# A change to a kernel

A Trainium2 kernel in raw Bass. Each change is traced through the code before it is run; then its result is given, and at the end why.

## The inputs

The reference program's inputs, by name, type and shape:

~~~text
x: float32 [4, 512, 256]
ctx_2048: float32 [4, 1024, 512]
mask_S_fk1: float32 [512]
mask_S_fk0: float32 [512]
L0_xattn_Wq: float32 [256, 1024]
L0_xattn_Wk: float32 [512, 1024]
L0_xattn_Wv: float32 [512, 1024]
L0_xattn_Wo: float32 [1024, 256]
L0_xattn_bo: float32 [256]
L0_xattn_token_indices_A: int32 [2]
L0_xattn_token_indices_B: int32 [2]
L1_xattn_wq: float32 [256, 256]
L1_xattn_wk: float32 [512, 64]
L1_xattn_wv: float32 [512, 64]
L1_xattn_wo: float32 [256, 256]
L1_xattn_norm_w: float32 [256]
L2_xattn_Wq: float32 [256, 1024]
L2_xattn_Wk: float32 [512, 1024]
L2_xattn_Wv: float32 [512, 1024]
L2_xattn_Wo: float32 [1024, 256]
L2_xattn_bo: float32 [256]
L2_xattn_token_indices_A: int32 [2]
L2_xattn_token_indices_B: int32 [2]
L3_xattn_Wq: float32 [256, 1024]
L3_xattn_Wk: float32 [512, 1024]
L3_xattn_Wv: float32 [512, 1024]
L3_xattn_Wo: float32 [1024, 256]
L3_xattn_bo: float32 [256]
L3_xattn_token_indices_A: int32 [2]
L3_xattn_token_indices_B: int32 [2]
~~~

## The kernel

This version passes the check below.

~~~python
from contextlib import ExitStack
import concourse.bass as bass
from concourse import mybir
ALU = mybir.AluOpType
ACT = mybir.ActivationFunctionType
F32 = mybir.dt.float32
F16 = mybir.dt.float16
I32 = mybir.dt.int32
AX_X = mybir.AxisListType.X
P = 128
B, TQ, C = 4, 512, 256
TK, CT = 1024, 512
CQ, CK, KT, QT = C // P, CT // P, TK // P, TQ // P
LAYERS, PAIRS, HD, GD = 4, 8, 64, 16
PER = PAIRS * B
N = LAYERS * PER
GROUPED = 1
WIDE = (0, 2, 3)
HALF = 512
RING = 6
SUPPRESS = 20.0
EPS = 1e-5
WS = 64.0
VS = 16.0
QS = HD ** -0.5 / WS
GQS = GD ** -0.5 / WS
WQ0, WK0, WV0 = 0, CQ * P, (CQ + CK) * P
WCOLS = WV0 + CK * P
BIG = 3.0e38
NONE = 4096
N_CONST = 8
FLAG_LO, FLAG_M, FLAG_GQ, FLAG_GK, FLAG_EPS = range(5)
ADDS = KT - 1
def layer_of(p):
    return p // PER
def pair_of(p):
    return p // B
def batch_of(p):
    return p % B
def first_of_wide(p):
    return 0 <= p < N and p % PER == 0 and layer_of(p) != GROUPED
def rms_batch(s):
    b = s - (GROUPED * PER - 2)
    return b if 0 <= b < B else None
def added(kt):
    return max(kt, 1)
def bank_users():
    users = []
    for s in range(-2, N + 1):
        if 0 <= s - 1 < N:
            users += [("pvb", s - 1), ("sum", s - 1)]
        if rms_batch(s) is not None:
            users.append(("ms", rms_batch(s)))
        if 0 <= s + 1 < N:
            users += [("v0", s + 1), ("v1", s + 1)]
        if 0 <= s + 2 < N:
            users.append(("k0", s + 2))
        if 0 <= s < N:
            users.append(("pva", s))
        if 0 <= s - 1 < N:
            users += [("out0", s - 1), ("out1", s - 1)]
        if 0 <= s + 1 < N:
            users.append(("nm", s + 1))
        if 0 <= s + 2 < N:
            users.append(("k1", s + 2))
            if first_of_wide(s + 2):
                users += [("bias", 8 * WIDE.index(layer_of(s + 2)) + i) for i in range(8)]
            users.append(("q", s + 2))
    return users
def reaches(eng, sem, value):
    if value > 0:
        eng.wait_ge(sem, value)
def build(nc, a, out):
    with ExitStack() as ctx:
        def sb(name, shape, dt):
            return ctx.enter_context(nc.sbuf_tensor(name, shape, dt))
        def sem(name):
            return ctx.enter_context(nc.semaphore(name))
        x32 = sb("x32", [P, CQ, B * TQ], F32)
        xh = sb("xh", [P, CQ, B * TQ], F16)
        xl = sb("xl", [P, CQ, B * TQ], F16)
        ctx_h = sb("ctx_h", [P, B, CK, TK], F16)
        ctx_l = sb("ctx_l", [P, B, CK, TK], F16)
        w_raw = sb("w_raw", [P, WCOLS], F32)
        w_h = sb("w_h", [P, 2, WCOLS], F16)
        w_l = sb("w_l", [P, 2, WCOLS], F16)
        wo_raw = sb("wo_raw", [P, C], F32)
        wo_h = sb("wo_h", [P, C], F16)
        wo_l = sb("wo_l", [P, C], F16)
        k_h = sb("k_h", [P, 3, TK], F16)
        k_l = sb("k_l", [P, 3, TK], F16)
        q_h = sb("q_h", [P, 3, TQ], F16)
        q_l = sb("q_l", [P, 3, TQ], F16)
        ext_q = sb("ext_q", [P, 2, TQ], F16)
        ext_k = sb("ext_k", [P, 2, TK], F16)
        bias_m = sb("bias_m", [P, QT, TK], F16)
        v32 = sb("v32", [P, 2, KT, P], F32)
        pt = sb("pt", [P, RING, 2 * TQ], F32)
        acc = sb("acc", [P, 2, 2 * TQ], F32)
        o_un = sb("o_un", [P, 2, TQ], F32)
        rinv = sb("rinv", [P, TQ], F32)
        o_h = sb("o_h", [P, TQ], F16)
        o_l = sb("o_l", [P, TQ], F16)
        nmx = sb("nmx", [P, 2, QT, 2], F32)
        nm_w = sb("nm_w", [P, QT, 2, HD], F16)
        sq = sb("sq", [P, CQ, TQ], F32)
        v_rms = sb("v_rms", [P, TQ], F32)
        y_rms = sb("y_rms", [P, TQ], F32)
        iota = sb("iota_sb", [P, TK], F16)
        ident = sb("ident_sb", [P, P], F16)
        ones = sb("ones_sb", [P, HD], F32)
        mean = sb("mean_sb", [P, P], F32)
        bias_q = sb("bias_q", [P, TQ], F16)
        flags = sb("flags_sb", [P, 5], F32)
        tok_i = sb("tok_i", [P, 3, 4], I32)
        tok_f = sb("tok_f", [P, 3, 4], F32)
        tok_w = sb("tok_w", [P, 3, 4], F32)
        bo = sb("bo_sb", [P, 3 * CQ], F32)
        norm_w = sb("norm_w_sb", [P, CQ], F32)
        stage = [pt[:, 2 * i:2 * i + 2, :].rearrange("p a n -> p (a n)").rearrange("p (c k) -> p c k", c=CK)
                 for i in range(3)]
        STAGE_OF = (0, 1, 2, 0, 1, 2, 1, 2)
        LAST_IN_STAGE = (3, 6, 7)
        mask_t = sq[:, 0, :]
        t_rms = sq[:, 0, :]
        own_t = sq[:].rearrange("p c t -> p (c t)").bitcast(F16)[:, 0:TK]
        other_t = sq[:].rearrange("p c t -> p (c t)").bitcast(F16)[:, TK:2 * TK]
        ps_st = ctx.enter_context(nc.psum_tensor("ps_st", [P, 2, 2, TQ], F32))
        ps_sm = ctx.enter_context(nc.psum_tensor("ps_sm", [P, 2, HALF], F32))
        ps_j = ctx.enter_context(nc.psum_tensor("ps_j", [P, 2, HALF], F32))
        s_const = sem("s_const")
        s_x_in = [sem(f"s_x_in{b}") for b in range(B)]
        s_ctx_in = [sem(f"s_ctx_in{i}") for i in range(3)]
        s_ctx_h = sem("s_ctx_h")
        s_ctx_l = sem("s_ctx_l")
        s_w_in = sem("s_w_in")
        s_wo_in = sem("s_wo_in")
        s_w_h = sem("s_w_h")
        s_w_l = sem("s_w_l")
        s_wo_h = sem("s_wo_h")
        s_wo_l = sem("s_wo_l")
        s_init = sem("s_init")
        s_ext_k = sem("s_ext_k")
        s_dve = sem("s_dve")
        s_act = sem("s_act")
        s_pool = sem("s_pool")
        s_xs = sem("s_xs")
        s_k = sem("s_k")
        s_k_h = sem("s_k_h")
        s_k_l = sem("s_k_l")
        s_q = sem("s_q")
        s_q_h = sem("s_q_h")
        s_q_l = sem("s_q_l")
        s_v = sem("s_v")
        s_v_sb = sem("s_v_sb")
        s_max_mm = sem("s_max_mm")
        s_max = sem("s_max")
        s_nm16 = sem("s_nm16")
        s_nm = sem("s_nm")
        s_ext_q = sem("s_ext_q")
        s_st = sem("s_st")
        s_exp = sem("s_exp")
        s_acc = sem("s_acc")
        s_pva = sem("s_pva")
        s_pva_sb = sem("s_pva_sb")
        s_pvb = sem("s_pvb")
        s_o_un = sem("s_o_un")
        s_sum = sem("s_sum")
        s_sum_sb = sem("s_sum_sb")
        s_rinv = sem("s_rinv")
        s_o = sem("s_o")
        s_o_h = sem("s_o_h")
        s_o_l = sem("s_o_l")
        s_out = sem("s_out")
        s_x = sem("s_x")
        s_bias = sem("s_bias")
        s_bias_sb = sem("s_bias_sb")
        s_sq = sem("s_sq")
        s_ms = sem("s_ms")
        s_ms_sb = sem("s_ms_sb")
        s_rsqrt = sem("s_rsqrt")
        s_xn = sem("s_xn")
        s_done = sem("s_done")
        order = bank_users()
        place = {user: n for n, user in enumerate(order)}
        def bank(kind, p):
            return ps_j[:, place[kind, p] % 2, :]
        def of_batch(t, b):
            return t[:, :, b * TQ:(b + 1) * TQ]
        block = ctx.enter_context(nc.Block())
        @block.sync
        def _(sp):
            def load_ctx(n):
                b, half = n // 2, n % 2
                if n >= 3:
                    earlier = max(m for m in range(n) if STAGE_OF[m] == STAGE_OF[n])
                    sp.wait_ge(s_ctx_l, earlier + 1)
                sp.dma_start(stage[STAGE_OF[n]], a["ctx_t"].rearrange("b (c p) k -> b p c k", p=P)
                             [b, :, :, half * HALF:(half + 1) * HALF]).then_inc(s_ctx_in[STAGE_OF[n]], 16)
            def load_w(w):
                layer, q = w // PAIRS, w % PAIRS
                reaches(sp, s_w_l, w)
                for col, name, chunks in ((WK0, "wk", CK), (WQ0, "wq", CQ), (WV0, "wv", CK)):
                    sp.dma_start(
                        w_raw[:, col:col + chunks * P].rearrange("p (c n) -> p c n", n=P),
                        a[f"{name}{layer}"].rearrange("(c p) n -> p c n", p=P)[:, :, q * P:(q + 1) * P],
                    ).then_inc(s_w_in, 16)
            def load_wo(w):
                layer, q = w // PAIRS, w % PAIRS
                reaches(sp, s_wo_l, w)
                sp.dma_start(wo_raw[:], a[f"wo{layer}"][q * P:(q + 1) * P, :]).then_inc(s_wo_in, 16)
            load_ctx(0)
            for dst, name in ((flags[:], "flags"), (iota[:], "iota"), (tok_i[:], "tokens"), (mask_t, "masks"),
                              (norm_w[:], "norm_w"), (bo[:], "bo"), (ident[:], "ident")):
                sp.dma_start(dst, a[name]).then_inc(s_const, 16)
            load_w(0)
            load_ctx(1)
            for b in range(B):
                if b == 1:
                    load_ctx(2)
                sp.dma_start(of_batch(x32, b), of_batch(a["x_t"].rearrange("(c p) t -> p c t", p=P), b)
                             ).then_inc(s_x_in[b], 16)
            for n in range(3, 6):
                load_ctx(n)
            load_w(1)
            load_wo(0)
            load_ctx(6)
            load_ctx(7)
            for w in range(1, N // B):
                if w + 1 < N // B:
                    load_w(w + 1)
                load_wo(w)
            for b in range(B):
                sp.wait_ge(s_x, 2 * (N - B + b) + 2)
                sp.dma_start(of_batch(out.rearrange("(c p) t -> p c t", p=P), b), of_batch(x32, b)
                             ).then_inc(s_done, 16)
            sp.wait_ge(s_done, 16 * B)
        @block.gpsimd
        def _(pool):
            G = nc.gpsimd
            chain = [0]
            def link(ins):
                chain[0] += 1
                ins.then_inc(s_pool, 1)
                pool.wait_ge(s_pool, chain[0])
            def split_x(layer, b):
                if layer == 0:
                    pool.wait_ge(s_x_in[b], 16)
                    pool.wait_ge(s_const, 16 * (N_CONST - 1))
                else:
                    done = PER * (layer - 1) + PER - B + b
                    pool.wait_ge(s_x, 2 * done + 2)
                    pool.wait_ge(s_q, done + 1)
                if layer == GROUPED:
                    pool.wait_ge(s_xn, b + 1)
                    src = sq[:]
                else:
                    src = of_batch(x32, b)
                link(G.tensor_scalar(of_batch(xh, b), src, 1.0, None, ALU.mult))
                last = G.tensor_tensor(of_batch(xl, b), src, of_batch(xh, b), ALU.subtract)
                if layer != GROUPED:
                    link(last)
                    w = WIDE.index(layer)
                    for c in range(CQ):
                        xb = x32[:, c, b * TQ:(b + 1) * TQ]
                        last = G.tensor_scalar(xb, xb, bo[:, w * CQ + c:w * CQ + c + 1], None, ALU.add)
                last.then_inc(s_xs, 1)
            def add(p, kt):
                n = KT * p + kt
                total = acc[:, p % 2, :]
                pool.wait_ge(s_exp, n + 1)
                if kt == 1:
                    reaches(pool, s_sum, p - 1)
                    first = pt[:, (n - 1) % RING, :]
                else:
                    pool.wait_ge(s_acc, ADDS * p + kt - 1)
                    first = total
                G.tensor_tensor(total, first, pt[:, n % RING, :], ALU.add).then_inc(s_acc, 1)
            def output_lo(p):
                pool.wait_ge(s_o_h, p + 1)
                reaches(pool, s_out, 2 * p)
                G.tensor_tensor(o_l[:], o_un[:, p % 2, :], o_h[:], ALU.subtract).then_inc(s_o_l, 1)
            for s in range(-2, N + 1):
                if 0 <= s + 2 < N and (s + 2) % PER < B and layer_of(s + 2) != GROUPED:
                    split_x(layer_of(s + 2), batch_of(s + 2))
                if 0 <= s < N:
                    for kt in range(1, 4):
                        add(s, kt)
                if 0 <= s - 1:
                    output_lo(s - 1)
                if rms_batch(s) is not None:
                    split_x(GROUPED, rms_batch(s))
                if 0 <= s < N:
                    for kt in range(4, KT):
                        add(s, kt)
        @block.tensor
        def _(pe):
            MM = nc.tensor.matmul
            filled = [0]
            def take(kind, p):
                n = filled[0]
                assert order[n] == (kind, p), (order[n], kind, p)
                filled[0] += 1
                if n >= 2:
                    before, m = order[n - 2]
                    if before == "pvb":
                        pe.wait_ge(s_o_un, m + 1)
                    elif before == "sum":
                        pe.wait_ge(s_sum_sb, m + 1)
                    elif before == "ms":
                        pe.wait_ge(s_ms_sb, m + 1)
                    elif before in ("v0", "v1"):
                        pe.wait_ge(s_v_sb, 2 * m + 1 + int(before[1]))
                    elif before in ("k0", "k1"):
                        pe.wait_ge(s_k_l, 2 * m + 1 + int(before[1]))
                    elif before == "pva":
                        pe.wait_ge(s_pva_sb, m + 1)
                    elif before in ("out0", "out1"):
                        pe.wait_ge(s_x, 2 * m + 1 + int(before[3]))
                    elif before == "nm":
                        pe.wait_ge(s_ext_q, m + 1)
                    elif before == "bias":
                        pe.wait_ge(s_bias_sb, m + 1)
                    else:
                        pe.wait_ge(s_q_l, m + 1)
                return bank(kind, p)
            def products(dst, pairs):
                n = 3 * len(pairs)
                terms = [t for lh, ll, rh, rl in pairs for t in ((lh, rh), (lh, rl), (ll, rh))]
                for i, (l, r) in enumerate(terms):
                    last = MM(dst, l, r, start=i == 0, stop=i == n - 1)
                return last
            def project_k(p, half):
                b, r = batch_of(p), pair_of(p) % 2
                keys = slice(half * HALF, (half + 1) * HALF)
                pe.wait_ge(s_w_l, pair_of(p) + 1)
                pe.wait_ge(s_ctx_l, 2 * b + half + 1)
                dst = take(f"k{half}", p)
                products(dst, [(w_h[:, r, WK0 + c * P:WK0 + (c + 1) * P], w_l[:, r, WK0 + c * P:WK0 + (c + 1) * P],
                                ctx_h[:, b, c, keys], ctx_l[:, b, c, keys]) for c in range(CK)]).then_inc(s_k, 1)
            def project_q(p):
                b, r = batch_of(p), pair_of(p) % 2
                pe.wait_ge(s_xs, B * layer_of(p) + b + 1)
                dst = take("q", p)
                products(dst, [(w_h[:, r, WQ0 + c * P:WQ0 + (c + 1) * P], w_l[:, r, WQ0 + c * P:WQ0 + (c + 1) * P],
                                of_batch(xh, b)[:, c], of_batch(xl, b)[:, c]) for c in range(CQ)]).then_inc(s_q, 1)
            def project_v(p, half):
                b, r = batch_of(p), pair_of(p) % 2
                dst = take(f"v{half}", p)
                for k in range(4):
                    kt = slice((half * 4 + k) * P, (half * 4 + k + 1) * P)
                    last = products(dst[:, k * P:(k + 1) * P],
                                    [(ctx_h[:, b, c, kt], ctx_l[:, b, c, kt],
                                      w_h[:, r, WV0 + c * P:WV0 + (c + 1) * P],
                                      w_l[:, r, WV0 + c * P:WV0 + (c + 1) * P]) for c in range(CK)])
                last.then_inc(s_v, 1)
            def project_out(p, c):
                pe.wait_ge(s_o_l, p + 1)
                pe.wait_ge(s_wo_l, pair_of(p) + 1)
                dst = take(f"out{c}", p)
                cc = slice(c * P, (c + 1) * P)
                products(dst, [(wo_h[:, cc], wo_l[:, cc], o_h[:], o_l[:])]).then_inc(s_out, 1)
            def maxima(p, u):
                t, half, r = u // 2, u % 2, p % 3
                if layer_of(p) == GROUPED:
                    pe.wait_ge(s_k_l, 2 * p + 1 + half)
                    pe.wait_ge(s_q_l, p + 1)
                else:
                    pe.wait_ge(s_k_h, 2 * p + 1 + half)
                    pe.wait_ge(s_q_h, p + 1)
                reaches(pe, s_max, 8 * p + u)
                for h in range(2):
                    d = slice(h * HD, (h + 1) * HD)
                    last = MM(ps_sm[:, h, :], q_h[d, r, t * P:(t + 1) * P], k_h[d, r, half * HALF:(half + 1) * HALF],
                              start=True, stop=True)
                last.then_inc(s_max_mm, 1)
            def rows_of_maxima(p):
                pe.wait_ge(s_nm16, p + 1)
                dst = take("nm", p)
                for t in range(QT):
                    last = MM(dst[:, t * P:(t + 1) * P], nm_w[:, t].rearrange("p h n -> p (h n)"), ident[:],
                              start=True, stop=True)
                last.then_inc(s_nm, 1)
            def scores(p, i):
                r, layer = p % 3, layer_of(p)
                pe.wait_ge(s_ext_q, p + 1)
                if layer != GROUPED:
                    pe.wait_ge(s_ext_k, 1 + WIDE.index(layer))
                else:
                    pe.wait_ge(s_ext_k, 2)
                reaches(pe, s_exp, KT * p + 2 * i)
                buf = 1 if layer in (1, 2) else 0
                for j in range(4):
                    kt, rows = 2 * i + j % 2, slice(32 * j, 32 * j + 32)
                    MM(ps_st[:, j % 2, j // 2, :], ext_k[rows, buf, kt * P:(kt + 1) * P], ext_q[rows, p % 2, :],
                       start=True, stop=False)
                if i == 0:
                    pe.wait_ge(s_q_l, p + 1)
                    pe.wait_ge(s_k_l, 2 * p + 2)
                for side in range(2):
                    kt = 2 * i + side
                    keys = slice(kt * P, (kt + 1) * P)
                    terms = ((k_h, q_h),) if layer == GROUPED else ((k_h, q_h), (k_h, q_l), (k_l, q_h))
                    for k, q in terms:
                        for h in range(2):
                            d = slice(h * HD, (h + 1) * HD)
                            last = MM(ps_st[:, side, h, :], k[d, r, keys], q[d, r, :], start=False, stop=k is terms[-1][0] and q is terms[-1][1])
                    last.then_inc(s_st, 1)
            def attend(p, part):
                pe.wait_ge(s_exp, KT * p + 4 * part + 4)
                pe.wait_ge(s_v_sb, 2 * p + 1 + part)
                dst = take("pvb" if part else "pva", p)
                for k in range(4):
                    kt = part * 4 + k
                    for h in range(2):
                        last = MM(dst[h * HD:(h + 1) * HD, :], v32[:, p % 2, kt, h * HD:(h + 1) * HD],
                                  pt[:, (KT * p + kt) % RING, h * TQ:(h + 1) * TQ], start=k == 0, stop=k == 3)
                last.then_inc(s_pvb if part else s_pva, 1)
            def sums(p):
                pe.wait_ge(s_acc, ADDS * (p + 1))
                dst = take("sum", p)
                for h in range(2):
                    last = MM(dst[h * HD:(h + 1) * HD, :], ones[:], acc[:, p % 2, h * TQ:(h + 1) * TQ], start=True,
                              stop=True)
                last.then_inc(s_sum, 1)
            def mean_squares(b):
                pe.wait_ge(s_sq, b + 1)
                dst = take("ms", b)
                for c in range(CQ):
                    last = MM(dst, mean[:], sq[:, c, :], start=c == 0, stop=c == CQ - 1)
                last.then_inc(s_ms, 1)
            def bias_matrix(layer):
                w = WIDE.index(layer)
                pe.wait_ge(s_ext_k, w + 1)
                buf = 1 if layer == 2 else 0
                for t in range(QT):
                    for half in range(2):
                        dst = take("bias", 8 * w + 2 * t + half)
                        MM(dst, bias_q[0:32, t * P:(t + 1) * P], ext_k[0:32, buf, half * HALF:(half + 1) * HALF],
                           start=True, stop=True).then_inc(s_bias, 1)
            pe.wait_ge(s_const, 16 * (N_CONST - 1))
            pe.wait_ge(s_init, 1)
            for s in range(-2, N + 1):
                now, nxt, far, past = 0 <= s < N, 0 <= s + 1 < N, 0 <= s + 2 < N, 0 <= s - 1 < N
                if now:
                    scores(s, 0)
                if nxt:
                    maxima(s + 1, 0)
                if past:
                    attend(s - 1, 1)
                if nxt:
                    maxima(s + 1, 1)
                if past:
                    sums(s - 1)
                if rms_batch(s) is not None:
                    mean_squares(rms_batch(s))
                if nxt:
                    project_v(s + 1, 0)
                    maxima(s + 1, 2)
                if now:
                    scores(s, 1)
                if nxt:
                    maxima(s + 1, 3)
                    project_v(s + 1, 1)
                    maxima(s + 1, 4)
                if far:
                    project_k(s + 2, 0)
                if nxt:
                    maxima(s + 1, 5)
                if now:
                    scores(s, 2)
                if nxt:
                    maxima(s + 1, 6)
                if now:
                    attend(s, 0)
                if nxt:
                    maxima(s + 1, 7)
                if past:
                    project_out(s - 1, 0)
                    project_out(s - 1, 1)
                if now:
                    scores(s, 3)
                if nxt:
                    rows_of_maxima(s + 1)
                if far:
                    project_k(s + 2, 1)
                    if first_of_wide(s + 2):
                        bias_matrix(layer_of(s + 2))
                    project_q(s + 2)
        @block.scalar
        def _(act):
            A = nc.scalar.activation
            chain = [0]
            def link(ins):
                chain[0] += 1
                ins.then_inc(s_act, 1)
                act.wait_ge(s_act, chain[0])
            def context_hi(n):
                act.wait_ge(s_ctx_in[STAGE_OF[n]], 16 * (1 + STAGE_OF[:n].count(STAGE_OF[n])))
                keys = slice(n % 2 * HALF, (n % 2 + 1) * HALF)
                A(ctx_h[:, n // 2, :, keys], stage[STAGE_OF[n]], ACT.Copy).then_inc(s_ctx_h, 1)
            def weights_hi(w):
                r = w % 2
                act.wait_ge(s_w_in, 48 * (w + 1))
                if w >= 2:
                    gone = B * (w - 1) - 1
                    act.wait_ge(s_v, 2 * gone + 2)
                    act.wait_ge(s_k, 2 * gone + 2)
                    act.wait_ge(s_q, gone + 1)
                if w // PAIRS == GROUPED:
                    for c in range(CQ):
                        cc = slice(WQ0 + c * P, WQ0 + (c + 1) * P)
                        A(w_h[:, r, cc], w_raw[:, cc], ACT.Copy, scale=norm_w[:, c:c + 1])
                    A(w_h[:, r, WK0:], w_raw[:, WK0:], ACT.Copy, scale=WS).then_inc(s_w_h, 1)
                else:
                    A(w_h[:, r], w_raw[:], ACT.Copy, scale=WS).then_inc(s_w_h, 1)
            def wo_hi(w):
                act.wait_ge(s_wo_in, 16 * (w + 1))
                reaches(act, s_out, 2 * B * w)
                A(wo_h[:], wo_raw[:], ACT.Copy, scale=WS).then_inc(s_wo_h, 1)
            def keys_hi(p, half):
                r, keys = p % 3, slice(half * HALF, (half + 1) * HALF)
                act.wait_ge(s_k, 2 * p + 1 + half)
                reaches(act, s_st, KT * (p - 2))
                if layer_of(p) == GROUPED:
                    A(k_l[:, r, keys], bank(f"k{half}", p), ACT.Copy, scale=flags[:, FLAG_GK:FLAG_GK + 1]
                      ).then_inc(s_k_h, 1)
                else:
                    A(k_h[:, r, keys], bank(f"k{half}", p), ACT.Copy, scale=1 / WS).then_inc(s_k_h, 1)
            def queries_hi(p):
                r = p % 3
                act.wait_ge(s_q, p + 1)
                reaches(act, s_st, KT * (p - 2))
                if layer_of(p) == GROUPED:
                    A(q_l[:, r, :], bank("q", p), ACT.Copy, scale=flags[:, FLAG_GQ:FLAG_GQ + 1]).then_inc(s_q_h, 1)
                else:
                    A(q_h[:, r, :], bank("q", p), ACT.Copy, scale=QS).then_inc(s_q_h, 1)
            def values(p, half):
                act.wait_ge(s_v, 2 * p + 1 + half)
                reaches(act, s_pvb if half else s_pva, p - 1)
                A(v32[:, p % 2, half * 4:half * 4 + 4, :], bank(f"v{half}", p).rearrange("p (k d) -> p k d", k=4),
                  ACT.Copy, scale=VS / WS).then_inc(s_v_sb, 1)
            def exponentials(p, kt):
                n = KT * p + kt
                act.wait_ge(s_st, n + 1)
                if n >= RING:
                    q, k = (n - RING) // KT, (n - RING) % KT
                    act.wait_ge(s_pvb if k >= 4 else s_pva, q + 1)
                    act.wait_ge(s_acc, ADDS * q + added(k))
                else:
                    act.wait_ge(s_ctx_l, LAST_IN_STAGE[n // 2] + 1)
                A(pt[:, n % RING, :], ps_st[:, kt % 2].rearrange("p h q -> p (h q)"), ACT.Exp).then_inc(s_exp, 1)
            def sums_out(p):
                act.wait_ge(s_sum, p + 1)
                reaches(act, s_o, p)
                A(rinv[:], bank("sum", p), ACT.Copy).then_inc(s_sum_sb, 1)
            def first_half_out(p):
                act.wait_ge(s_pva, p + 1)
                reaches(act, s_o_l, p - 1)
                A(o_un[:, p % 2, :], bank("pva", p), ACT.Copy).then_inc(s_pva_sb, 1)
            def output_hi(p):
                act.wait_ge(s_o, p + 1)
                reaches(act, s_out, 2 * p)
                A(o_h[:], o_un[:, p % 2, :], ACT.Copy).then_inc(s_o_h, 1)
            def root_mean_squares(b):
                act.wait_ge(s_ms, b + 1)
                reaches(act, s_xn, b)
                A(v_rms[:], bank("ms", b), ACT.Identity, bias=flags[:, FLAG_EPS:FLAG_EPS + 1]).then_inc(s_ms_sb, 1)
                act.wait_ge(s_ms_sb, b + 1)
                link(A(y_rms[:], v_rms[:], ACT.Ln))
                A(y_rms[:], y_rms[:], ACT.Exp, scale=-0.5).then_inc(s_rsqrt, 1)
            def bias_out(layer):
                w = WIDE.index(layer)
                for t in range(QT):
                    for half in range(2):
                        n = 8 * w + 2 * t + half
                        act.wait_ge(s_bias, n + 1)
                        reaches(act, s_max, 8 * PER * layer)
                        A(bias_m[:, t, half * HALF:(half + 1) * HALF], bank("bias", n), ACT.Copy).then_inc(s_bias_sb, 1)
            act.wait_ge(s_const, 16 * (N_CONST - 1))
            act.wait_ge(s_init, 1)
            context_hi(0)
            weights_hi(0)
            for n in range(1, 4):
                context_hi(n)
            for s in range(-2, N + 1):
                now, nxt, far, past = 0 <= s < N, 0 <= s + 1 < N, 0 <= s + 2 < N, 0 <= s - 1 < N
                if nxt:
                    queries_hi(s + 1)
                if s == -1:
                    for n in range(4, 8):
                        context_hi(n)
                if now:
                    exponentials(s, 0)
                    exponentials(s, 1)
                if past:
                    sums_out(s - 1)
                if rms_batch(s) is not None:
                    root_mean_squares(rms_batch(s))
                if nxt:
                    values(s + 1, 0)
                if now:
                    exponentials(s, 2)
                    exponentials(s, 3)
                if nxt:
                    values(s + 1, 1)
                if past:
                    output_hi(s - 1)
                if far:
                    keys_hi(s + 2, 0)
                if now and s % B == 0 and pair_of(s) + 1 < N // B:
                    weights_hi(pair_of(s) + 1)
                if now:
                    exponentials(s, 4)
                    exponentials(s, 5)
                    first_half_out(s)
                    exponentials(s, 6)
                    exponentials(s, 7)
                    if s % B == 0:
                        wo_hi(pair_of(s))
                if far:
                    keys_hi(s + 2, 1)
                    if first_of_wide(s + 2):
                        bias_out(layer_of(s + 2))
        @block.vector
        def _(dve):
            V = nc.vector
            chain = [0]
            def link(ins):
                chain[0] += 1
                ins.then_inc(s_dve, 1)
                dve.wait_ge(s_dve, chain[0])
            def split_lo(dst, src, scale, hi):
                return V.scalar_tensor_tensor(dst, src, scale, hi, ALU.mult, ALU.subtract)
            def flag(i):
                return flags[:, i:i + 1]
            def context_lo(n):
                dve.wait_ge(s_ctx_h, n + 1)
                keys = slice(n % 2 * HALF, (n % 2 + 1) * HALF)
                V.tensor_tensor(ctx_l[:, n // 2, :, keys], stage[STAGE_OF[n]], ctx_h[:, n // 2, :, keys],
                                ALU.subtract).then_inc(s_ctx_l, 1)
            def weights_lo(w):
                r = w % 2
                dve.wait_ge(s_w_h, w + 1)
                if w // PAIRS == GROUPED:
                    for c in range(CQ):
                        cc = slice(WQ0 + c * P, WQ0 + (c + 1) * P)
                        split_lo(w_l[:, r, cc], w_raw[:, cc], norm_w[:, c:c + 1], w_h[:, r, cc])
                    split_lo(w_l[:, r, WK0:], w_raw[:, WK0:], WS, w_h[:, r, WK0:]).then_inc(s_w_l, 1)
                else:
                    split_lo(w_l[:, r], w_raw[:], WS, w_h[:, r]).then_inc(s_w_l, 1)
            def wo_lo(w):
                dve.wait_ge(s_wo_h, w + 1)
                split_lo(wo_l[:], wo_raw[:], WS, wo_h[:]).then_inc(s_wo_l, 1)
            def token_rows(w):
                buf = 1 if w == 1 else 0
                if w == 1:
                    dve.wait_ge(s_init, 1)
                elif w == 2:
                    dve.wait_ge(s_st, KT * PER)
                    dve.wait_ge(s_bias, 8)
                def equal(i):
                    return tok_f[:, w, i:i + 1]
                V.tensor_scalar(own_t, iota[:], equal(0), None, ALU.is_equal)
                link(V.tensor_scalar(other_t, iota[:], equal(2), None, ALU.is_equal))
                V.scalar_tensor_tensor(own_t, iota[:], equal(1), own_t, ALU.is_equal, ALU.max)
                link(V.scalar_tensor_tensor(other_t, iota[:], equal(3), other_t, ALU.is_equal, ALU.max))
                V.scalar_tensor_tensor(ext_k[:, buf, :], own_t, flag(FLAG_M), other_t, ALU.add, ALU.is_gt
                                       ).then_inc(s_ext_k, 1)
                dve.wait_ge(s_ext_k, w + 1)
            def keys_lo(p, half):
                r, keys = p % 3, slice(half * HALF, (half + 1) * HALF)
                dve.wait_ge(s_k_h, 2 * p + 1 + half)
                to, hi = (k_h, k_l) if layer_of(p) == GROUPED else (k_l, k_h)
                split_lo(to[:, r, keys], bank(f"k{half}", p), 1 / WS, hi[:, r, keys]).then_inc(s_k_l, 1)
            def queries_lo(p):
                r = p % 3
                dve.wait_ge(s_q_h, p + 1)
                if layer_of(p) == GROUPED:
                    split_lo(q_h[:, r, :], bank("q", p), GQS, q_l[:, r, :]).then_inc(s_q_l, 1)
                else:
                    split_lo(q_l[:, r, :], bank("q", p), QS, q_h[:, r, :]).then_inc(s_q_l, 1)
            def maxima(p, u):
                t, half = u // 2, u % 2
                dve.wait_ge(s_max_mm, 8 * p + u + 1)
                if u == 0:
                    reaches(dve, s_nm16, p)
                if layer_of(p) == GROUPED:
                    V.tensor_reduce(nmx[:, half, t, :], ps_sm[:], AX_X, ALU.max, negate=True).then_inc(s_max, 1)
                    return
                dve.wait_ge(s_bias_sb, 8 * WIDE.index(layer_of(p)) + u + 1)
                for h in range(2):
                    last = V.tensor_tensor_reduce(
                        out=ps_sm[:, h, :], in0=ps_sm[:, h, :], in1=bias_m[:, t, half * HALF:(half + 1) * HALF], scale=-1.0,
                        scalar=BIG, op0=ALU.add, op1=ALU.min, accum_out=nmx[:, half, t, h:h + 1])
                last.then_inc(s_max, 1)
            def both_halves(p):
                dve.wait_ge(s_max, 8 * p + 8)
                reaches(dve, s_nm, p)
                first, second = (nmx[:, i].rearrange("p t h -> p (t h)").unsqueeze(2).broadcast_to([P, 2 * QT, HD])
                                 for i in range(2))
                V.tensor_tensor(nm_w[:].rearrange("p t h n -> p (t h) n"), first, second, ALU.min).then_inc(s_nm16, 1)
            def extra_rows(p):
                dve.wait_ge(s_nm, p + 1)
                reaches(dve, s_st, KT * (p - 1))
                dst = ext_q[:, p % 2, :]
                if layer_of(p) == GROUPED:
                    V.tensor_scalar(dst, bank("nm", p), flag(FLAG_M), None, ALU.mult).then_inc(s_ext_q, 1)
                else:
                    V.scalar_tensor_tensor(dst, bank("nm", p), flag(FLAG_M), bias_q[:], ALU.mult, ALU.add
                                           ).then_inc(s_ext_q, 1)
            def second_half(p):
                dve.wait_ge(s_pvb, p + 1)
                dve.wait_ge(s_pva_sb, p + 1)
                o = o_un[:, p % 2, :]
                V.tensor_tensor(o, bank("pvb", p), o, ALU.add).then_inc(s_o_un, 1)
            def reciprocal(p, part):
                dve.wait_ge(s_sum_sb, p + 1)
                r = rinv[:, part * 256:(part + 1) * 256]
                V.reciprocal(r, r).then_inc(s_rinv, 1)
            def normalize(p):
                dve.wait_ge(s_rinv, 2 * p + 2)
                dve.wait_ge(s_o_un, p + 1)
                o = o_un[:, p % 2, :]
                V.tensor_tensor(o, o, rinv[:], ALU.mult).then_inc(s_o, 1)
            def add_out(p, c):
                dve.wait_ge(s_out, 2 * p + c + 1)
                reaches(dve, s_x, 2 * (p - B) + c + 1)
                xs = x32[:, c, batch_of(p) * TQ:(batch_of(p) + 1) * TQ]
                V.scalar_tensor_tensor(xs, bank(f"out{c}", p), 1 / (WS * VS), xs, ALU.mult, ALU.add).then_inc(s_x, 1)
            def squares(b):
                dve.wait_ge(s_x, 2 * (GROUPED * PER - B + b) + 2)
                reaches(dve, s_xs, B * GROUPED + b)
                xb = of_batch(x32, b)
                V.tensor_tensor(sq[:], xb, xb, ALU.mult).then_inc(s_sq, 1)
            def normed(b):
                dve.wait_ge(s_rsqrt, b + 1)
                dve.wait_ge(s_ms, b + 1)
                link(V.tensor_tensor(t_rms, y_rms[:], y_rms[:], ALU.mult))
                link(V.tensor_tensor(t_rms, t_rms, v_rms[:], ALU.mult))
                link(V.tensor_scalar(t_rms, t_rms, -0.5, 1.5, ALU.mult, ALU.add))
                link(V.tensor_tensor(y_rms[:], t_rms, y_rms[:], ALU.mult))
                for c in range(CQ):
                    last = V.tensor_tensor(sq[:, c, :], of_batch(x32, b)[:, c], y_rms[:], ALU.mult)
                last.then_inc(s_xn, 1)
            V.memset(ones[:], 1.0)
            V.memset(mean[:], 1.0 / C)
            dve.wait_ge(s_const, 16 * (N_CONST - 1))
            link(V.tensor_scalar(norm_w[:], norm_w[:], WS, None, ALU.mult))
            link(V.tensor_copy(tok_f[:], tok_i[:]))
            link(V.tensor_scalar(tok_w[:], tok_f[:], 0.0, float(TK), ALU.is_lt, ALU.mult))
            link(V.tensor_tensor(tok_f[:], tok_f[:], tok_w[:], ALU.add))
            link(V.tensor_scalar(mask_t, mask_t, -1.0, 1.0, ALU.mult, ALU.add))
            link(V.tensor_scalar(mask_t, mask_t, -SUPPRESS, None, ALU.mult))
            link(V.tensor_copy(bias_q[:], mask_t))
            link(V.tensor_scalar(sq[:, 1, :], bias_q[:], flag(FLAG_LO), None, ALU.mult))
            V.tensor_tensor(bias_q[:], mask_t, sq[:, 1, :], ALU.subtract).then_inc(s_init, 1)
            context_lo(0)
            weights_lo(0)
            context_lo(1)
            dve.wait_ge(s_init, 1)
            token_rows(0)
            context_lo(2)
            context_lo(3)
            for s in range(-2, N + 1):
                now, nxt, far, past = 0 <= s < N, 0 <= s + 1 < N, 0 <= s + 2 < N, 0 <= s - 1 < N
                if nxt:
                    queries_lo(s + 1)
                if s == -1:
                    for n in range(4, 8):
                        context_lo(n)
                if nxt:
                    maxima(s + 1, 0)
                if past:
                    second_half(s - 1)
                if nxt:
                    maxima(s + 1, 1)
                if past:
                    reciprocal(s - 1, 0)
                if nxt:
                    maxima(s + 1, 2)
                    maxima(s + 1, 3)
                if past:
                    reciprocal(s - 1, 1)
                    normalize(s - 1)
                if rms_batch(s) is not None:
                    normed(rms_batch(s))
                if nxt:
                    maxima(s + 1, 4)
                if far:
                    keys_lo(s + 2, 0)
                if now and s % B == 0 and pair_of(s) + 1 < N // B:
                    weights_lo(pair_of(s) + 1)
                if nxt:
                    for u in range(5, 8):
                        maxima(s + 1, u)
                    both_halves(s + 1)
                if past:
                    add_out(s - 1, 0)
                    add_out(s - 1, 1)
                if nxt:
                    extra_rows(s + 1)
                if now and s % B == 0:
                    wo_lo(pair_of(s))
                if far:
                    keys_lo(s + 2, 1)
                if rms_batch(s + 1) is not None:
                    squares(rms_batch(s + 1))
                if s == 4:
                    token_rows(1)
                if s == 2 * PER - 20:
                    token_rows(2)
def constants(np):
    rows = np.arange(P)
    flags = np.zeros((P, 5), np.float32)
    flags[:, FLAG_LO] = np.isin(rows % 32, (1, 3))
    flags[:, FLAG_M] = rows % 32 == 4
    flags[:, FLAG_GQ] = GQS * (rows % HD // GD >= 2)
    flags[:, FLAG_GK] = (rows % HD // GD % 2 == 1) / WS
    flags[:, FLAG_EPS] = EPS
    iota = np.tile(np.arange(TK, dtype=np.float16), (P, 1))
    return {"ident": np.eye(P, dtype=np.float16), "flags": flags, "iota": iota}
def kernel(**inputs):
    import numpy as np
    import concourse.bacc as bacc
    from concourse.bass_utils import run_bass_kernel_spmd
    def get(name):
        return np.ascontiguousarray(inputs[name])
    arrays = constants(np)
    arrays["x_t"] = np.ascontiguousarray(get("x").reshape(B * TQ, C).T)
    arrays["ctx_t"] = np.ascontiguousarray(get("ctx_2048").transpose(0, 2, 1))
    mask_a, mask_b = get("mask_S_fk1"), get("mask_S_fk0")
    masks = np.ones((P, TQ), np.float32)
    tokens = np.full((P, len(WIDE), 4), NONE, np.int32)
    tok = [(get(f"L{layer}_xattn_token_indices_A"), get(f"L{layer}_xattn_token_indices_B")) for layer in WIDE]
    for quarter in range(4):
        r = 32 * quarter
        masks[r:r + 2], masks[r + 2:r + 4] = mask_a, mask_b
        for i, (tok_a, tok_b) in enumerate(tok):
            tokens[r:r + 2, i, 0:2], tokens[r:r + 2, i, 2:4], tokens[r + 2:r + 4, i, 0:2] = tok_a, tok_b, tok_b
    arrays["masks"], arrays["tokens"] = masks, tokens
    for i, layer in enumerate(WIDE):
        for name in ("Wq", "Wk", "Wv", "Wo"):
            arrays[f"{name.lower()}{layer}"] = get(f"L{layer}_xattn_{name}")
    arrays["bo"] = np.ascontiguousarray(
        np.stack([get(f"L{layer}_xattn_bo") for layer in WIDE]).reshape(len(WIDE) * CQ, P).T)
    heads, groups, blocks = 16, 4, HD // GD
    wq = get("L1_xattn_wq").reshape(C, heads, 1, GD)
    arrays["wq1"] = np.ascontiguousarray(np.repeat(wq, blocks, 2).reshape(C, heads * HD))
    wk = get("L1_xattn_wk").reshape(CT, groups, 1, GD)
    arrays["wk1"] = np.ascontiguousarray(np.repeat(wk, heads // groups * blocks, 2).reshape(CT, heads * HD))
    wv = np.zeros((CT, heads, HD), np.float32)
    wv[:, :, :GD] = np.repeat(get("L1_xattn_wv").reshape(CT, groups, GD), heads // groups, 1)
    arrays["wv1"] = wv.reshape(CT, heads * HD)
    wo = np.zeros((heads, HD, C), np.float32)
    wo[:, :GD] = get("L1_xattn_wo").reshape(heads, GD, C)
    arrays["wo1"] = wo.reshape(heads * HD, C)
    arrays["norm_w"] = np.ascontiguousarray(get("L1_xattn_norm_w").reshape(CQ, P).T)
    nc = bacc.Bacc("TRN2", target_bir_lowering=False, num_devices=1)
    a = {k: nc.dram_tensor(k, v.shape, mybir.dt.from_np(v.dtype), kind="ExternalInput").ap()
         for k, v in arrays.items()}
    out = nc.dram_tensor("out_t", (C, B * TQ), F32, kind="ExternalOutput").ap()
    build(nc, a, out)
    got = run_bass_kernel_spmd(nc, [arrays], core_ids=[0]).results[0]["out_t"]
    return np.ascontiguousarray(got.T).reshape(B, TQ, C)
~~~

## The check

Each version is built for the chip and then run in the instruction-level simulator with its race detector on. The run must end, and the outputs must be finite and agree with the reference within bounds. A version can fail by a data race, a semaphore race, a deadlock, NaN or inf, wrong values, a read of memory that it has not written, or a refusal by the build. The simulator fills memory that was never written with NaN and refuses most reads of bytes that still belong to an earlier tile.

## Change 1, to the kernel above

~~~diff
--- before.py
+++ after.py
@@ -54,18 +54,17 @@
         if 0 <= s + 1 < N:
             users += [("v0", s + 1), ("v1", s + 1)]
         if 0 <= s + 2 < N:
-            users.append(("k0", s + 2))
+            users += [("k0", s + 2), ("q", s + 2)]
         if 0 <= s < N:
             users.append(("pva", s))
         if 0 <= s - 1 < N:
             users += [("out0", s - 1), ("out1", s - 1)]
-        if 0 <= s + 1 < N:
-            users.append(("nm", s + 1))
         if 0 <= s + 2 < N:
             users.append(("k1", s + 2))
             if first_of_wide(s + 2):
                 users += [("bias", 8 * WIDE.index(layer_of(s + 2)) + i) for i in range(8)]
-            users.append(("q", s + 2))
+        if 0 <= s + 1 < N:
+            users.append(("nm", s + 1))
     return users
 def reaches(eng, sem, value):
     if value > 0:
@@ -286,10 +285,10 @@
                 if 0 <= s < N:
                     for kt in range(1, 4):
                         add(s, kt)
+                if rms_batch(s) is not None:
+                    split_x(GROUPED, rms_batch(s))
                 if 0 <= s - 1:
                     output_lo(s - 1)
-                if rms_batch(s) is not None:
-                    split_x(GROUPED, rms_batch(s))
                 if 0 <= s < N:
                     for kt in range(4, KT):
                         add(s, kt)
@@ -383,29 +382,33 @@
                 last.then_inc(s_nm, 1)
             def scores(p, i):
                 r, layer = p % 3, layer_of(p)
+                if 0 <= p < N:
+                    reaches(pe, s_exp, KT * p + 2 * i)
+                    if i == 0:
+                        pe.wait_ge(s_q_l, p + 1)
+                        pe.wait_ge(s_k_l, 2 * p + 2)
+                for side in range(2):
+                    if 0 <= p < N:
+                        kt = 2 * i + side
+                        keys = slice(kt * P, (kt + 1) * P)
+                        terms = ((k_h, q_h),) if layer == GROUPED else ((k_h, q_h), (k_h, q_l), (k_l, q_h))
+                        for n, (k, q) in enumerate(terms):
+                            for h in range(2):
+                                d = slice(h * HD, (h + 1) * HD)
+                                MM(ps_st[:, side, h, :], k[d, r, keys], q[d, r, :], start=n == 0, stop=False)
+                    if 0 <= p + 1 < N:
+                        maxima(p + 1, 2 * i + side)
+                if not 0 <= p < N:
+                    return
                 pe.wait_ge(s_ext_q, p + 1)
-                if layer != GROUPED:
-                    pe.wait_ge(s_ext_k, 1 + WIDE.index(layer))
-                else:
-                    pe.wait_ge(s_ext_k, 2)
-                reaches(pe, s_exp, KT * p + 2 * i)
+                pe.wait_ge(s_ext_k, 2 if layer == GROUPED else 1 + WIDE.index(layer))
                 buf = 1 if layer in (1, 2) else 0
                 for j in range(4):
                     kt, rows = 2 * i + j % 2, slice(32 * j, 32 * j + 32)
-                    MM(ps_st[:, j % 2, j // 2, :], ext_k[rows, buf, kt * P:(kt + 1) * P], ext_q[rows, p % 2, :],
-                       start=True, stop=False)
-                if i == 0:
-                    pe.wait_ge(s_q_l, p + 1)
-                    pe.wait_ge(s_k_l, 2 * p + 2)
-                for side in range(2):
-                    kt = 2 * i + side
-                    keys = slice(kt * P, (kt + 1) * P)
-                    terms = ((k_h, q_h),) if layer == GROUPED else ((k_h, q_h), (k_h, q_l), (k_l, q_h))
-                    for k, q in terms:
-                        for h in range(2):
-                            d = slice(h * HD, (h + 1) * HD)
-                            last = MM(ps_st[:, side, h, :], k[d, r, keys], q[d, r, :], start=False, stop=k is terms[-1][0] and q is terms[-1][1])
-                    last.then_inc(s_st, 1)
+                    last = MM(ps_st[:, j % 2, j // 2, :], ext_k[rows, buf, kt * P:(kt + 1) * P], ext_q[rows, p % 2, :],
+                              start=False, stop=True)
+                    if j >= 2:
+                        last.then_inc(s_st, 1)
             def attend(p, part):
                 pe.wait_ge(s_exp, KT * p + 4 * part + 4)
                 pe.wait_ge(s_v_sb, 2 * p + 1 + part)
@@ -442,51 +445,33 @@
             pe.wait_ge(s_init, 1)
             for s in range(-2, N + 1):
                 now, nxt, far, past = 0 <= s < N, 0 <= s + 1 < N, 0 <= s + 2 < N, 0 <= s - 1 < N
-                if now:
-                    scores(s, 0)
-                if nxt:
-                    maxima(s + 1, 0)
+                scores(s, 0)
                 if past:
                     attend(s - 1, 1)
-                if nxt:
-                    maxima(s + 1, 1)
-                if past:
                     sums(s - 1)
                 if rms_batch(s) is not None:
                     mean_squares(rms_batch(s))
                 if nxt:
                     project_v(s + 1, 0)
-                    maxima(s + 1, 2)
-                if now:
-                    scores(s, 1)
-                if nxt:
-                    maxima(s + 1, 3)
+                scores(s, 1)
+                if nxt:
                     project_v(s + 1, 1)
-                    maxima(s + 1, 4)
                 if far:
                     project_k(s + 2, 0)
-                if nxt:
-                    maxima(s + 1, 5)
-                if now:
-                    scores(s, 2)
-                if nxt:
-                    maxima(s + 1, 6)
+                    project_q(s + 2)
+                scores(s, 2)
                 if now:
                     attend(s, 0)
-                if nxt:
-                    maxima(s + 1, 7)
                 if past:
                     project_out(s - 1, 0)
                     project_out(s - 1, 1)
-                if now:
-                    scores(s, 3)
-                if nxt:
-                    rows_of_maxima(s + 1)
+                scores(s, 3)
                 if far:
                     project_k(s + 2, 1)
                     if first_of_wide(s + 2):
                         bias_matrix(layer_of(s + 2))
-                    project_q(s + 2)
+                if nxt:
+                    rows_of_maxima(s + 1)
         @block.scalar
         def _(act):
             A = nc.scalar.activation
@@ -585,8 +570,6 @@
                 context_hi(n)
             for s in range(-2, N + 1):
                 now, nxt, far, past = 0 <= s < N, 0 <= s + 1 < N, 0 <= s + 2 < N, 0 <= s - 1 < N
-                if nxt:
-                    queries_hi(s + 1)
                 if s == -1:
                     for n in range(4, 8):
                         context_hi(n)
@@ -604,10 +587,11 @@
                     exponentials(s, 3)
                 if nxt:
                     values(s + 1, 1)
+                if far:
+                    keys_hi(s + 2, 0)
+                    queries_hi(s + 2)
                 if past:
                     output_hi(s - 1)
-                if far:
-                    keys_hi(s + 2, 0)
                 if now and s % B == 0 and pair_of(s) + 1 < N // B:
                     weights_hi(pair_of(s) + 1)
                 if now:
@@ -764,18 +748,14 @@
             context_lo(3)
             for s in range(-2, N + 1):
                 now, nxt, far, past = 0 <= s < N, 0 <= s + 1 < N, 0 <= s + 2 < N, 0 <= s - 1 < N
-                if nxt:
-                    queries_lo(s + 1)
                 if s == -1:
                     for n in range(4, 8):
                         context_lo(n)
                 if nxt:
                     maxima(s + 1, 0)
+                    maxima(s + 1, 1)
                 if past:
                     second_half(s - 1)
-                if nxt:
-                    maxima(s + 1, 1)
-                if past:
                     reciprocal(s - 1, 0)
                 if nxt:
                     maxima(s + 1, 2)
@@ -785,25 +765,27 @@
                     normalize(s - 1)
                 if rms_batch(s) is not None:
                     normed(rms_batch(s))
-                if nxt:
-                    maxima(s + 1, 4)
                 if far:
                     keys_lo(s + 2, 0)
+                    queries_lo(s + 2)
                 if now and s % B == 0 and pair_of(s) + 1 < N // B:
                     weights_lo(pair_of(s) + 1)
                 if nxt:
-                    for u in range(5, 8):
-                        maxima(s + 1, u)
-                    both_halves(s + 1)
+                    maxima(s + 1, 4)
+                    maxima(s + 1, 5)
                 if past:
                     add_out(s - 1, 0)
                     add_out(s - 1, 1)
                 if nxt:
-                    extra_rows(s + 1)
+                    maxima(s + 1, 6)
+                    maxima(s + 1, 7)
+                    both_halves(s + 1)
                 if now and s % B == 0:
                     wo_lo(pair_of(s))
                 if far:
                     keys_lo(s + 2, 1)
+                if nxt:
+                    extra_rows(s + 1)
                 if rms_batch(s + 1) is not None:
                     squares(rms_batch(s + 1))
                 if s == 4:
~~~

### Trace

**Step 1. The hunks.**
- `bank_users`: `q(s+2)` moves after `k0`; `nm(s+1)` moves to the end. Touches the two `ps_j` banks.
- Pool: `split_x(GROUPED, b)` goes before `output_lo(s-1)`.
- PE `scores`: products open the group, `maxima(p+1, 2i+side)` sits between sides, the `ext_k`×`ext_q` matmuls close it and carry `s_st`. Touches `ps_st`, `ps_sm`.
- PE loop: `scores` is called for every s, `project_q` comes earlier, `rows_of_maxima` last.
- ACT: `queries_hi(s+2)` after `keys_hi(s+2,0)`, both before `output_hi`.
- DVE: `queries_lo(s+2)` after `keys_lo(s+2,0)`; maxima regrouped as 0-1, 2-3, 4-5, 6-7; `extra_rows` after `keys_lo(s+2,1)`.

**Step 2. Does PE issue match `order`, which `take` asserts?** Middle trip: pvb, sum, (ms), v0, v1, k0, q, pva, out0, out1, k1, (bias×8), nm. The PE loop yields attend(s-1,1), sums, mean_squares, v0, v1, k0, q, attend(s,0), out0, out1, k1, bias, nm. At s=-2: k0, q, k1, bias. At s=-1: v0, v1, k0, q, k1, nm. At s=N: pvb, sum, out0, out1. All equal.

**Step 3. Edge calls of `scores`.** `scores(-2,i)`: p+1=-1, nothing is emitted and it returns. `scores(-1,i)` emits maxima(0,2i) and maxima(0,2i+1), then returns. `scores(N-1)` emits no maxima, and `scores(N)` emits nothing. Every u from 0 to 7 is issued once per p, in order.

**Step 4. Accumulation in `ps_st`.** For each (side,h), `start=n==0` is true on the first term for both h, then false. The closing matmul j writes (j%2, j//2), so each of the four banks gets one, with `start=False, stop=True`. In grouped layers there is one term, again with start true. Interleaved maxima write `ps_sm`, in other banks, so no written-bits of `ps_st` are cleared. Row tiles: bank (side,h) is filled from rows 64h to 64h+63; j=0,1 use rows 0-63 for h=0 and j=2,3 use rows 64-127 for h=1. Writers of one bank therefore share row groups, and the different-row-tile collision of the Trainium skill's PSUM page does not arise. Only the fp32 summation order changes.

**Step 5. Is `s_st` early for a side?** The increment at j=2 follows j=0 (side 0, h0) and is on (side 0, h1); j=3 follows j=1. The skill's tensor-engine page has matmuls completing in program order, so `s_st >= n+1` covers both banks of side n%2. Exp reads side 0 while j=3 writes side 1, another bank.

**Step 6. Reuse guarded by `s_st`.** `queries_hi(s+2)` writes slot (s+2)%3=(s-1)%3 and waits 8s, which means scores(s-1,3) has closed; products and maxima of s-1 came earlier on PE. `extra_rows(s+1)` also waits 8s, and last reads of that `ext_q` slot are the closing matmuls of s-1, which now carry the count themselves. `token_rows(2)` waits 256, hence all layer 0 reads of `ext_k` buffer 0. Before `sq` is reused there, DVE has passed queries_lo(35), which depends on `s_xs` 8, the last grouped split.

**Step 7. Are project_q's weights present?** It has no `s_w_l` wait, but `project_k(s+2,0)` directly before it waits `pair_of(p)+1`. Slot overwrite: at s=4j, `weights_hi(j+1)` waits for q, k and v through 4j-1, the last users of that slot. All were issued earlier.

**Step 8. Middle trip, bank waits against engine orders.**
- pvb waits k1(s+1), finished in DVE trip s-1; sum waits ext_q(s), also trip s-1.
- v0 waits `s_sum_sb` (or `s_o_un` in no case with ms present, since sum is then two back; without ms pvb is two back). The first part needs correcting in Step 9.

**Step 9. Correction and continuation.** Without ms: v0 waits pvb's `s_o_un`, v1 waits sum. With ms: ms waits pvb, v0 waits sum, v1 waits ms. `second_half(s-1)` stands behind DVE maxima(s+1,0) and (s+1,1), both issued in `scores(s,0)`. `sums_out` follows exponentials 0 and 1, also fed there.
- k0 waits values(s+1,0); q waits values(s+1,1), behind exponentials 2 and 3, fed by `scores(s,1)`.
- `scores(s,2)`: maxima(s+1,5) needs DVE maxima 4, behind keys_lo(s+2,0), queries_lo(s+2), weights_lo. k0 and q were issued; ACT reaches `weights_hi` after `output_hi`, which needs `normalize(s-1)`, earlier on DVE.
- pva waits k0; out0 waits q; out1 waits `first_half_out(s)`, behind exponentials 4 and 5, fed by `scores(s,2)`, with pva issued.
- `scores(s,3)`: maxima 7 needs DVE maxima 6, behind add_out(s-1), whose matmuls precede.
- k1 waits out0; nm waits out1. DVE's `wo_lo` needs `wo_hi` after exponentials 6 and 7, fed by `scores(s,3)`.
- keys_lo(s+2,1) needs k1, issued before nm, and extra_rows comes after it.
No cycle.

**Step 10. Trips with bias.** At s=62: bias0 waits out1, bias1 waits keys_lo(64,1), bias2 waits the first `bias_out`, which waits `s_max` 512, i.e. maxima(63,7), issued in `scores(62,3)`. ACT does keys_hi(64,1) before bias_out. nm waits the seventh bias copy. At s=-2, bias0 waits `s_q_l` 1 and bias1 waits k1(0); queries_hi/lo(0) are now in that trip.

**Step 11. Grouped entry, s=30.** project_q(32) needs `s_xs` 5. Pool does adds(30,1..3), needing exponentials through 3, fed by `scores(30,1)`; then split waits `s_xn` 1. `normed(0)` needs ms, issued early, maxima(31,0..3), and ACT's root before values. Could `output_lo(29)` block it? ACT's `output_hi(29)` now follows queries_hi(32), which needs the split; the Pool move places the split first, so the loop is cut. `squares(1)` waits `s_xs` 5 at the trip's end, already reachable. For wide s=62, split waits x of p=60, added in trip 61.

**Step 12. Start.** At s=-1, ACT and DVE finish contexts 4-7 before values(0,0); their loads depend only on `s_ctx_l` and `s_w_l` 1. The last ctx wait, for p=2, is in trip 0. No PE work stands in that path.

**Step 13. Weighing.** No operand type or space changes, and no count or order disagrees. The riskiest access is queries written a trip earlier into a three-slot buffer, closed by `reaches(act, s_st, KT * (p - 2))`; the riskiest ordering is the grouped split, closed by its place before `output_lo`. The forecast is a pass.

Verdict before the run: it passes the check (chance of passing: 91 in 100).

### Result

The version passed the check. It also gave the right result on a Trainium2 chip.

## Why change 1 passed

A near version deadlocked:

~~~text
DeadlockException: Deadlock detected!
simulate(): machine quiescent with 6 timeline(s) still parked — deadlock:
  Core 0: ACT waits for PE, PE waits for PL, PL waits for ACT.
  Core 0: ACT is stuck at I-42463 (EventSemaphore, just before kernel.py:520): s_q (Sem125) is 32 and must be >= 33. PE I-12815 (Matmult, kernel.py:330) would add 1, but comes 6 instructions after I-12809, where PE is stuck; 95 more instructions would add to it.
[cut]
~~~

From that version to this one:

~~~diff
--- before.py
+++ after.py
@@ -286,8 +286,8 @@
                     for kt in range(1, 4):
                         add(s, kt)
+                if rms_batch(s) is not None:
+                    split_x(GROUPED, rms_batch(s))
                 if 0 <= s - 1:
                     output_lo(s - 1)
-                if rms_batch(s) is not None:
-                    split_x(GROUPED, rms_batch(s))
                 if 0 <= s < N:
                     for kt in range(4, KT):
~~~

Change 1 places `queries_hi(s + 2)` ahead of `output_hi(s - 1)` on ACT. At s=30 this could close a ring. `queries_hi(32)` waits for `s_q` 33 from `project_q(32)`. That projection waits for `s_xs` 5, the first grouped split on Pool. In the near version Pool runs `output_lo(29)` before that split, and it waits for `s_o_h` 30, which `output_hi(29)` gives only after `queries_hi(32)` on the same ACT queue.

The near version's message fits: ACT waits for PE, PE for PL, PL for ACT, with `s_q` at 32 and 33 needed. The missing increment comes 6 instructions after the stuck one, and `project_q` issues 6 matmuls (3 terms for each of `CQ` = 2). The Pool wait itself is not printed, but the code leaves only `pool.wait_ge(s_o_h, p + 1)` with p=29: Pool's other waits for ACT are on `s_exp`, and exponentials 0 to 3 of p=30, which the first three adds need, precede `queries_hi(32)`.

The passing version calls `split_x(GROUPED, rms_batch(s))` before `output_lo(s - 1)`. The split needs `s_xn` 1, whose path through `normalize(29)`, the mean squares and the root needs neither `output_hi(29)` nor `output_lo(29)`. Each queue meets its waits in program order, and no wait may depend on a later instruction of its own queue. That rule is read from the code and the message.

The trace in hindsight. Step 11 decided it: it traced s=30 and named the Pool order that cuts the ring, which the near version's deadlock confirms. Step 12 has two false statements. The first is "The last ctx wait, for p=2, is in trip 0." `project_k(3, half)` waits for `s_ctx_l` 7 and 8 in trip s=1; p=2 waits for 5 and 6 in trip 0. The forecast is untouched, since those copies are issued at s=-1. The second is "No PE work stands in that path.": on ACT, contexts 4-7 stand behind `keys_hi(0, 0)`, `queries_hi(0)`, `keys_hi(0, 1)` and `bias_out(0)` of trip -2, which wait for PE. That too is harmless, because the PE work of trip -2 needs none of contexts 4-7. Step 4's claim about row tiles rests on inference, because the Trainium skill's PSUM page measures collisions between row tiles of one tiling mode, while 64-row and 32-row matmuls mix here. The right result on the chip speaks for it in this run.

To carry over. When a projection and its evacuation move earlier in a software-pipelined kernel, take the trip where its input comes from another engine and check that this engine's producer does not stand behind a wait on work that now follows the evacuation.
